# A change to a kernel

A Trainium2 kernel in raw Bass for eight cores. Each change is traced through the code before it is run; then its result is given, and at the end why.

## The inputs

From the reference program:

~~~python
kernel_name = 'mk_sandwich_d1_jaxref_1024_9f6f2f'
~~~

The reference program's inputs, by name, type and shape, before any split over the cores:

~~~text
L0_attn_x: float32 [8, 2048, 1024]
L0_attn_ln1_w: float32 [1024]
L0_attn_ln1_b: float32 [1024]
L0_attn_Wqk: float32 [256, 1024]
L0_attn_bqk: float32 [256]
L0_attn_Wv: float32 [2048, 1024]
L0_attn_bv: float32 [2048]
L0_attn_Wg: float32 [2048, 1024]
L0_attn_bg: float32 [2048]
L0_attn_Wo: float32 [1024, 2048]
L0_attn_bo: float32 [1024]
L0_attn_ln2_w: float32 [1024]
L0_attn_ln2_b: float32 [1024]
L0_attn_gamma: float32 [4, 256]
L0_attn_beta: float32 [4, 256]
L0_attn_pos_emb: float32 [65]
L0_ffn_W_fc: float32 [4096, 1024]
L0_ffn_b_fc: float32 [4096]
L0_ffn_A_fc: float32 [16, 1024]
L0_ffn_B_fc: float32 [4096, 16]
L0_ffn_W_proj: float32 [1024, 4096]
L0_ffn_b_proj: float32 [1024]
L0_ffn_A_proj: float32 [16, 4096]
L0_ffn_B_proj: float32 [1024, 16]
~~~

## The kernel

This version passes the check below. Parts that the changes do not touch are left out, as marked.

~~~python
import math
import numpy as np
import concourse.bass as bass
import concourse.mybir as mybir
from concourse.bass_utils import run_bass_kernel_spmd
F32 = mybir.dt.float32
BF16 = mybir.dt.bfloat16
AX = mybir.AxisListType.X
AF = mybir.ActivationFunctionType
OP = mybir.AluOpType
NCORES = 8
T = 2048
D = 1024
DQK = 256
E = 2048
FF = 4096
G = 64
NT = T // 128
ND = D // 128
NF = FF // 128
EPS = 1e-5
PI = math.pi
INV2PI = 1.0 / (2.0 * PI)
PI_LO = float(np.nextafter(np.float32(np.pi), np.float32(0.0)))
LORA_SCALING = 2.0
MAGIC = float(1.5 * 2 ** 23)
PORD = list(range(16, 20)) + list(range(24, 32)) + list(range(16)) + \
    list(range(20, 24))
HEAD_ORDER = (3, 0, 2, 1)
def proj_after(o1):
    return o1 >= 4 and o1 % 3 != 0
NP1 = sum(proj_after(o) for o in range(NF))
GATE_ORDER = [(g, k, e)
              for g, k in ((0, 0), (0, 1), (1, 0), (0, 2), (1, 1), (0, 3),
                           (1, 2), (1, 3), (2, 0), (2, 1), (2, 2), (2, 3),
                           (3, 0), (3, 1), (3, 2), (3, 3))
              for e in range(4)]
GATE_AT = {it: n for n, it in enumerate(GATE_ORDER)}
GATE_FILL = ((32, 34, 46), (46, 48, 59), (59, 61, 62), (62, 64, 64))
def gates_beside(k):
    if k == 0:
        return []
    return [(0, k - 1, e) for e in range(4)] + \
        ([(1, k - 2, e) for e in range(4)] if k > 1 else [])
def y_count(k, c):
    return c // 2 + 1 if k == 0 else 8 * k - 4 + c + 1
LN_STEPS = NT + 3
def ln_slots(i):
    return (0 if i < NT else 1 if i < NT + 2 else 2), min(max(i, 1), 3)
class Count:
    def __init__(self):
        self.n = 0
    def up(self):
        self.n += 1
        return 1
def build_nc():
    nc = bass.Bass("TRN2", target_bir_lowering=False)
    dr = lambda name, shape, dt, kind: nc.dram_tensor(name, shape, dt, kind=kind).ap()
    x_h = dr("x", [T, D], F32, "ExternalInput")
    wqk_h = dr("wqk", [128, 8 * DQK], F32, "ExternalInput")
    wv_h = dr("wv", [4, 128, 8 * 512], F32, "ExternalInput")
    wg_h = dr("wg", [4, 128, 8 * 512], F32, "ExternalInput")
# ... lines 63 to 76 left out
    scr_q = nc.dram_tensor("scr_q", [2, 128], F32, kind="Internal").ap()
    x2_scr = nc.dram_tensor("scr_x2", [T, D], BF16, kind="Internal").ap()
    KB = 1024
    RU = 16512
    RW = RU + 64 * KB
    RY = RW + 64 * KB
    RX = RY + 32 * KB
    RS = RX + 16 * KB
    RC = RS + 16 * KB
    def at(name, cols, dt, offset):
        return nc.alloc_sbuf_tensor_at(name, [128, cols], dt, offset=offset)
    U = at("U", 32768, BF16, RU)
    H = at("H", 32768, BF16, RU)
    TAB = at("TAB", 32768, BF16, RU)
    ZX = at("ZX", 32768, BF16, RU)
    ANG = at("ANG", 16384, F32, RU)
    TABv = TAB[:, :].rearrange("p (k s c) -> p k s c", k=4, s=16)
    ANGv = ANG[:, :].rearrange("p (k s c) -> p k s c", k=4, s=8)
    TURN = ANGv[:, :, 2, :]
    RND = ANGv[:, :, 3, :]
    M1 = TABv[:, 0:2, 15, :]
    M2 = TABv[:, 2:4, 15, :]
    def u_at(k, ei):
        return U[:, (k * 16 + ei) * 512:(k * 16 + ei + 1) * 512]
    def zx_at(t):
        i = t % 8
        o = ((i // 2) * 16 + 11 + 2 * (i % 2)) * 512
        return ZX[:, o:o + 1024]
    V = at("V", 8192, BF16, RW)
    WA = at("WA", 4096, BF16, RW + 16 * KB)
    WC = at("WC", 4096, BF16, RW + 24 * KB)
    LKT = at("LKT", 4096, BF16, RW + 32 * KB)
    WB = at("WB", 4096, BF16, RW + 40 * KB)
    LQ = at("LQ", 4096, BF16, RW + 48 * KB)
    ATT = at("ATT", 2048, BF16, RW + 56 * KB)
    LINKV = at("LINKV", 1024, BF16, RW + 60 * KB)
    WQK = at("WQK", 2048, BF16, RW + 60 * KB)
    XB = at("XB", 3 * 1024, BF16, RW)
    ZT = [at("ZT%d" % i, 1024, BF16, RW + o * KB)
          for i, o in enumerate((6, 8, 56))]
    OL = at("OL", 1024, BF16, RW + 10 * KB)
    Z2 = at("Z2", 2 * 1024, BF16, RW + 12 * KB)
    WF = WB
    WOL = at("WOL", 4096, BF16, RW + 32 * KB)
    WPJ = at("WPJ", 32 * 1024, BF16, RW)
    WPX = at("WPX", 4 * 1024, BF16, RX)
    WOX = at("WOX", 8 * 1024, BF16, RX)
    def wpj_at(f):
        if 20 <= f < 24:
            return WPX[:, (f - 20) * 1024:(f - 19) * 1024]
        return WPJ[:, f * 1024:(f + 1) * 1024]
    def wo_at(ei):
        if ei < 8:
            return WOX[:, ei * 1024:(ei + 1) * 1024]
        w = WC if ei < 12 else WOL
        return w[:, (ei % 4) * 1024:(ei % 4 + 1) * 1024]
    Y = at("Y", 16384, BF16, RY)
    OUT = at("OUT", 2 * 1024, F32, RY)
    X2T = at("X2T", 2 * 1024, BF16, RY + 8 * KB)
    def y_at(h, c, lo, n):
        o = (h * 8 + c) * 1024 + lo
        return Y[:, o:o + n]
    QK = at("QK", 2 * 1024, BF16, RX)
    UB = at("UB", 2 * 1024, BF16, RX + 4 * KB)
    LKF = at("LKF", 1024, BF16, RX + 8 * KB)
    QQ = at("QQ", 1024, BF16, RX + 10 * KB)
    QKK = at("QKK", 1024, BF16, RX + 12 * KB)
    SQ = at("SQ", 256, F32, RX + 14 * KB)
    BPJ = at("BPJ", 1024, BF16, RX + 8 * KB)
    APJ = at("APJ", 1024, BF16, RX + 10 * KB)
    BPJF = at("BPJF", 1024, F32, RX + 12 * KB)
    STG = at("STG", 4 * 1024, F32, RS)
    def stg_at(n):
        return STG[:, (n % 4) * 1024:(n % 4 + 1) * 1024]
    pos = [RC]
    def const(name, cols, dt):
        size = cols * (4 if dt == F32 else 2)
        t = at(name, cols, dt, pos[0])
        pos[0] += (size + 31) // 32 * 32
        return t
# ... lines 157 to 159 left out
    BRW = const("BRW", 1024, BF16)
    BV = at("BV", E, BF16, pos[0])
    BFCT = const("BFCT", 2048, BF16)
    AFC = const("AFC", 256, BF16)
    IDON = const("IDON", 256, BF16)
    IDENT = IDON[:, 0:128]
    ONES = IDON[:, 128:256]
    COLS = const("COLS", 146, F32)
    LN1W = COLS[:, 0:8]
    LN1B = COLS[:, 8:16]
    GAMT = COLS[:, 16:24]
    BETT = COLS[:, 24:32]
    BQK = COLS[:, 32:34]
    BGC = COLS[:, 34:50]
    BFCC = COLS[:, 50:82]
    BIAS64 = COLS[:, 82:146]
    PIDX = const("PIDX", 1, F32)
    FREQ = const("FREQ", 1, F32)
    HPI = const("HPI", 1, F32)
    EPSC = const("EPSC", 1, F32)
    E16 = const("E16", 1, F32)
    NE16 = const("NE16", 1, F32)
    PSC = const("PSC", 1, F32)
    ST6 = const("ST6", 4 * 12, F32)
    MV = const("MV", 2 * 8, F32)
    VR = const("VR", 2 * 4, F32)
    RV = const("RV", 2 * 4, F32)
    LA = const("LA", 2 * 4, F32)
    LB = const("LB", 2 * 4, F32)
    NM = const("NM", 2 * 4, F32)
    NHALF = const("NHALF", 4, F32)
    MXP = const("MXP", 64, F32)
    MXC = const("MXC", 2, F32)
    QS = const("QS", 8, F32)
    QS2 = const("QS2", 8, F32)
    FSC = at("FSC", 2 * 128, F32, RC + 4 * KB)
    T2P = at("T2P", 1024, BF16, RC)
    PP = [nc.alloc_psum_tensor("PP%d" % i, [128, 1024], F32) for i in range(4)]
    def ffn1_ps(h, o1):
        return PP[(o1 + 1) % 3 if h == 0 else o1 % 3]
    def bank(b):
        return PP[b // 2][:, (b % 2) * 512:(b % 2 + 1) * 512]
    sm = nc.alloc_semaphore
    ld_s = sm("ld_consts")
    brw_s = sm("ld_v_bias")
# ... lines 205 to 208 left out
    stg_s = [sm("staged%d" % i) for i in range(4)]
    wqk_s = sm("ld_wqk")
    wv_s = [sm("ld_wv%d" % i) for i in range(4)]
    wg_s = [sm("ld_wg%d" % i) for i in range(4)]
# ... lines 213 to 222 left out
    turn_s = sm("turns")
    rs_s = sm("rsqrt_done")
    ms_s = sm("memsets")
    yTmm_s = sm("yT_mm")
# ... lines 227 to 243 left out
    yev_s = sm("yT_out")
    tab_s = sm("sincos")
    qkev_s = sm("qk_out")
    vev_s = sm("v_out")
    gev_s = sm("gate_out")
# ... lines 249 to 259 left out
    ang_s = sm("angles")
    cosa_s = sm("cos_angles")
    xvar_s = sm("x_var")
    yd_s = sm("yT_out_vec")
# ... lines 264 to 266 left out
    lkev_s = sm("lkT_out")
    att_s = sm("att_done")
# ... lines 269 to 276 left out
    with nc.Block() as block:
        @block.sync
        def _(sp):
            for n in range(NT):
                if n >= 4:
                    sp.wait_ge(zdone_s, n - 3)
                sp.dma_start(out=stg_at(n), in_=x_h[n * 128:(n + 1) * 128, :]
                             ).then_inc(stg_s[n % 4], 16)
            for i in range(64):
                if i < 4:
# ... lines 287 to 290 left out
                sp.dma_start(out=stg_at(i), in_=src
                             ).then_inc(stg_s[i % 4], 16)
            def spread_max(r):
                sp.wait_ge(mxs_s, r + 1)
                sp.dma_start(out=scr_q[r:r + 1, :].rearrange("o p -> p o"),
                             in_=MXC[:, r:r + 1]).then_inc(qsc_s[r], 16)
                sp.wait_ge(qsc_s[r], 16)
                sp.dma_start(out=FSC[:, r * 128:(r + 1) * 128],
                             in_=scr_q[r:r + 1, :].broadcast_to([128, 128])
                             ).then_inc(qsc_s[r], 16)
            spread_max(0)
            for o1 in range(4):
                sp.wait_ge(mx_s, 61 + o1)
                sp.dma_start(out=stg_at(o1), in_=wfc_h[o1]
                             ).then_inc(stg_s[o1 % 4], 16)
            spread_max(1)
            order = [("f", o1) for o1 in range(4)]
# ... lines 308 to 313 left out
            for n in range(4, len(order)):
# ... lines 315 to 325 left out
                kind, i = order[n - 4]
                sp.wait_ge(q1_s if kind == "f" else q2_s, i + 1)
                kind, i = order[n]
                src = wfc_h[i % NF] if kind == "f" else wpj_h[PORD[i]]
                sp.dma_start(out=stg_at(n), in_=src
                             ).then_inc(stg_s[n % 4], 16)
            for nh in range(2):
                cols = slice(nh * 512, (nh + 1) * 512)
# ... lines 334 to 340 left out
        def _(g):
            def rstd(n, lo, hi):
                g.wait_ge(xvar_s, n + 1)
                g.tensor_tensor(out=RV[:, lo:hi], in0=VR[:, lo:hi],
                                in1=NHALF[:, 0:hi - lo], op=OP.pow
                                ).then_inc(rs_s, 1)
            g.iota(PIDX[:, :], [[1, 1]], channel_multiplier=1,
                   allow_small_or_imprecise_dtypes=True).then_inc(idx_s, 1)
            g.iota(RND, [[512, 4], [1, 512]], channel_multiplier=0,
                   allow_small_or_imprecise_dtypes=True).then_inc(idx_s, 1)
            g.memset(HPI[:, :], PI_LO / 2).then_inc(ms_s, 1)
            g.memset(EPSC[:, :], EPS).then_inc(ms_s, 1)
            g.memset(NHALF[:, :], -0.5).then_inc(ms_s, 1)
            for r in range(4):
                g.dma_start(out=BV[32 * r:32 * r + 1, :], in_=bv_h
                            ).then_inc(brw_s, 16)
            g.wait_ge(ang_s, 2)
            g.tensor_tensor(out=TURN, in0=TURN, in1=RND, op=OP.subtract
                            ).then_inc(turn_s, 1)
            g.wait_ge(ms_s, 3)
            rstd(0, 0, 2)
            g.wait_ge(stg_s[2], 16)
            g.dma_start(out=WQK[:, :], in_=wqk_h).then_inc(wqk_s, 16)
            g.dma_start(out=WA[:, :], in_=wv_h[0]).then_inc(wv_s[0], 16)
            rstd(1, 2, 4)
            g.memset(ATT[:, :], 0.0).then_inc(ms_s, 1)
            g.wait_ge(stg_s[2], 32)
            g.dma_start(out=WB[:, :], in_=wg_h[0]).then_inc(wg_s[0], 16)
            rstd(2, 4, 8)
            rstd(3, 0, 4)
            g.dma_start(out=WC[:, :], in_=wg_h[1]).then_inc(wg_s[1], 16)
            rstd(4, 4, 8)
            g.dma_start(out=LN2W[:, :], in_=ln2w_h).then_inc(ln2_s, 16)
            g.dma_start(out=LN2B[:, :], in_=ln2b_h).then_inc(ln2_s, 16)
            g.dma_start(out=AFC[:, :], in_=afc_h).then_inc(lor_s, 16)
            g.wait_ge(vmm_s, 16)
            g.dma_start(out=WA[:, :], in_=wv_h[1]).then_inc(wv_s[1], 16)
            g.wait_ge(gmm_s, GATE_AT[0, 3, 3] + 1)
            g.dma_start(out=WB[:, :], in_=wg_h[2]).then_inc(wg_s[2], 16)
            g.wait_ge(gmm_s, 32)
            g.dma_start(out=WC[:, :], in_=wv_h[2]).then_inc(wv_s[2], 16)
            g.wait_ge(vmm_s, 32)
            g.dma_start(out=WA[:, :], in_=wg_h[3]).then_inc(wg_s[3], 16)
            for r in range(2):
                g.dma_start(out=BRW[32 * r:32 * r + 1, :], in_=bo_h
                            ).then_inc(bo_s, 16)
            g.wait_ge(att_s, 4)
            g.wait_ge(rope_s, 16)
            g.wait_ge(gmm_s, 40)
            g.dma_start(out=WOX[:, 0:4096], in_=wo_h[0]).then_inc(wo_s, 16)
            g.wait_ge(gmm_s, 48)
            g.dma_start(out=WB[:, :], in_=wv_h[3]).then_inc(wv_s[3], 16)
            g.wait_ge(pamm_s, 24)
            g.dma_start(out=WOX[:, 4096:8192], in_=wo_h[1]).then_inc(wo_s, 16)
# ... lines 395 to 418 left out
            for i in range(3):
                g.wait_ge(st_s[i], 16 * len(range(i, NT, 3)))
            g.wait_ge(fmm_s, NF)
            for t in range(NT + 1):
# ... lines 423 to 435 left out
        def _(pe):
            def lk_transpose(r):
                pe.wait_ge(rope_s, 4 * r + 1)
                for c2 in range(2):
                    if r < 3:
                        pe.wait_ge(yev_s, y_count(r + 1, 6 + c2))
                    elif c2 == 0:
                        pe.wait_ge(att_s, r)
                    else:
                        pe.wait_ge(lkev_s, 2 * r)
                    for tt in range(4):
                        m = pe.matmul(bank(6 + c2)[:, tt * 128:(tt + 1) * 128],
                                      LKF[:, c2 * 512 + tt * 128:
                                          c2 * 512 + (tt + 1) * 128],
                                      IDENT, start=True, stop=True)
                    m.then_inc(lktmm_s, 1)
            def scores(r):
                pe.wait_ge(rope_s, 4 * r + 3)
                pe.wait_ge(lkev_s, 2 * r + 1)
                for p in range(4):
                    for c2 in range(2):
                        m = pe.matmul(bank(6)[:, p * 128:(p + 1) * 128],
                                      QKK[:, c2 * 512 + p * 128:
                                          c2 * 512 + (p + 1) * 128],
                                      QQ[:, c2 * 512 + p * 128:
                                         c2 * 512 + (p + 1) * 128],
                                      start=c2 == 0, stop=c2 == 1)
                m.then_inc(scmm_s, 1)
            def v_pair(gr, k, pr):
                w = (WA, WA, WC, WB)[gr]
                if pr == 0:
                    if k == 0:
                        pe.wait_ge(wv_s[gr], 16)
                        if gr:
                            pe.wait_ge(lkvev_s, 2 * gr)
                    if gr or k:
                        pe.wait_ge(vev_s, 16 * gr + 4 * k)
                    for tt in range(4):
                        rw = 32 * tt
                        pe.matmul(bank(tt), ONES[rw:rw + 1, :],
                                  BV[rw:rw + 1, gr * 512:(gr + 1) * 512],
                                  start=True, stop=False)
                for tt in (2 * pr, 2 * pr + 1):
                    for c in range(ND):
                        m = pe.matmul(
                            bank(tt),
                            y_at(k // 2, c, (k % 2) * 512 + tt * 128, 128),
                            w[:, c * 512:(c + 1) * 512],
                            start=False, stop=c == ND - 1)
                    m.then_inc(vmm_s, 1)
            def gate_item(gr, k, e):
                w = (WB, WC, WB, WA)[gr]
                if k == 0 and e == 0:
                    pe.wait_ge(wg_s[gr], 16)
                ng = GATE_AT[gr, k, e]
                if ng in (0, 1, 4, 5, 12, 13):
                    pe.wait_ge(qkev_s, {0: 4, 4: 6, 12: 8}[ng - e] - 1 + e)
                else:
                    pe.wait_ge(gev_s, ng - 1)
                for c in range(ND):
                    m = pe.matmul(
                        bank(4 + ng % 2),
                        w[:, c * 512 + e * 128:c * 512 + (e + 1) * 128],
                        y_at(k // 2, c, (k % 2) * 512, 512),
                        start=c == 0, stop=c == ND - 1)
                m.then_inc(gmm_s, 1)
            def gate_chunk(gr, k):
                for e in range(4):
                    gate_item(gr, k, e)
            def linkv(gr):
                pe.wait_ge(vev_s, 16 * (gr + 1))
                if gr == 0:
                    pe.wait_ge(lkev_s, 8)
                for m2 in range(2):
                    for t in range(NT):
                        m = pe.matmul(bank(m2),
                                      LKT[:, t * DQK + m2 * 128:
                                          t * DQK + (m2 + 1) * 128],
                                      V[:, t * 512:(t + 1) * 512],
                                      start=t == 0, stop=t == NT - 1)
                    m.then_inc(lkvmm_s, 1)
            def attend(gr, k, e0):
                for e in (e0, e0 + 1):
                    n = 16 * gr + 4 * k + e
                    ps = bank(6 + n % 2)
                    if n == 0:
                        pe.wait_ge(att_s, 4)
                        pe.wait_ge(rope_s, 16)
                    elif n >= 2:
# ... lines 525 to 541 left out
            def wo_tile(t):
                if t % 4 == 0:
                    pe.wait_ge(gt_s, 48 + 4 * (t // 4 + 1))
                if t == 2:
                    pe.wait_ge(gev_s, 64)
                elif t >= 3:
                    pe.wait_ge(zev_s, t - 2)
# ... lines 549 to 564 left out
            def y_transpose0():
                for tt in range(4):
                    pe.wait_ge(zdone_s, tt + 1)
                    for c in range(ND):
                        m = pe.matmul(bank(c)[:, tt * 128:(tt + 1) * 128],
                                      zx_at(tt)[:, c * 128:(c + 1) * 128],
                                      IDENT, start=True, stop=True)
                        if tt == 3:
                            m.then_inc(yTmm_s, 1)
            def y_transpose(k, c):
                b = 4 + c % 4 if k == 1 else 6 + c % 2
                if c == 0:
                    pe.wait_ge(zdone_s, 4 * k + 4)
                if k == 1:
                    if c < 2:
                        pe.wait_ge(qkev_s, c + 1)
                    elif c >= 4:
                        pe.wait_ge(yev_s, y_count(1, c - 4))
                elif c >= 2:
                    pe.wait_ge(yev_s, y_count(k, c - 2))
                elif c == 0:
                    pe.wait_ge(att_s, k - 1)
                else:
                    pe.wait_ge(lkev_s, 2 * k - 2)
                for tt in range(4):
                    m = pe.matmul(
                        bank(b)[:, tt * 128:(tt + 1) * 128],
                        zx_at(4 * k + tt)[:, c * 128:(c + 1) * 128],
                        IDENT, start=True, stop=True)
                m.then_inc(yTmm_s, 1)
            def qk_chunk(k):
                pe.wait_ge(yev_s, y_count(k, 7))
                if k == 0:
                    pe.wait_ge(yd_s, 4)
                    pe.wait_ge(wqk_s, 16)
                for qc in range(2):
                    if k >= 2:
                        pe.wait_ge(gev_s, (3, 11)[k - 2] + qc)
                    for c in range(ND):
                        m = pe.matmul(bank(4 + qc),
                                      WQK[:, c * 256 + qc * 128:
                                          c * 256 + (qc + 1) * 128],
                                      y_at(k // 2, c, (k % 2) * 512, 512),
                                      start=c == 0, stop=c == ND - 1)
                    m.then_inc(qkmm_s, 1)
            pe.wait_ge(ld_s, 32)
            y_transpose0()
            for k in range(4):
                if k:
                    lk_transpose(k - 1)
                qk_chunk(k)
                if k:
                    scores(k - 1)
                else:
                    pe.wait_ge(brw_s, 64)
                v_pair(0, k, 0)
                v_pair(0, k, 1)
                items = gates_beside(k)
                for n, it in enumerate(items):
                    gate_item(*it)
                    if k < 3:
                        for c in range(n * 8 // len(items),
                                       (n + 1) * 8 // len(items)):
                            y_transpose(k + 1, c)
                if k == 0:
                    for c in range(ND):
                        y_transpose(1, c)
            lk_transpose(3)
            gate_chunk(0, 3)
            scores(3)
            gate_chunk(1, 2)
            gate_chunk(1, 3)
            for gr in range(4):
                g0, g1, g2 = GATE_FILL[gr]
                linkv(gr)
# ... lines 640 to 667 left out
            def lora1(h):
                for nh in range(2):
                    for c in range(ND):
                        for j in range(4):
                            m = pe.matmul(
                                PP[3][32 * j:32 * j + 32,
                                      nh * 512:(nh + 1) * 512],
                                AFC[:, c * 32:(c + 1) * 32],
                                y_at(h, c, nh * 512, 512),
                                start=c == 0, stop=c == ND - 1)
                m.then_inc(t1mm_s, 1)
# ... lines 679 to 725 left out
            def ffn2_step(ps, i, f, first):
                for nh in range(2):
                    pe.matmul(ps[:, nh * 512:(nh + 1) * 512],
                              H[:, f * 1024 + i * 128:
                                f * 1024 + (i + 1) * 128],
                              wpj_at(f)[:, nh * 512:(nh + 1) * 512],
                              start=first, stop=False)
            def ffn2_halves(ps, i):
                for nh in range(2):
                    cols = slice(nh * 512, (nh + 1) * 512)
                    for f in range(NF):
                        pe.matmul(ps[:, cols],
                                  H[:, f * 1024 + i * 128:
                                    f * 1024 + (i + 1) * 128],
                                  wpj_at(f)[:, cols], start=f == 0,
                                  stop=False)
                    m = pe.matmul(ps[:, cols], T2P[:, i * 128:(i + 1) * 128],
                                  BPJ[:, cols], start=False, stop=True)
                    m.then_inc(f2mm_s if nh else f2h_s, 1)
            def ffn2_end(ps, i):
                for nh in range(2):
                    m = pe.matmul(ps[:, nh * 512:(nh + 1) * 512],
                                  T2P[:, i * 128:(i + 1) * 128],
                                  BPJ[:, nh * 512:(nh + 1) * 512],
                                  start=False, stop=True)
                m.then_inc(f2mm_s, 1)
# ... lines 752 to 803 left out
        def _(a):
# ... lines 805 to 812 left out
            a.wait_ge(ld_s, 32)
            def head(r, j):
                hidx = HEAD_ORDER[j]
                n = 4 * r + j
                if n >= 2:
                    a.wait_ge(rope_s, n - 1)
                if j == 0:
                    a.wait_ge(qkev_s, 2 * r + 2)
                for c2 in range(2):
                    q = (r % 2) * 1024 + c2 * 512
                    o = (n % 2) * 1024 + c2 * 512
                    a.activation(out=UB[:, o:o + 512], in_=QK[:, q:q + 512],
                                 func=ident,
                                 bias=BETT[:, 4 * c2 + hidx:4 * c2 + hidx + 1],
                                 scale=GAMT[:, 4 * c2 + hidx:
                                            4 * c2 + hidx + 1]
                                 ).then_inc(ub_s, 1)
            def v_out(gr, k):
                for tt in range(4):
                    n = 16 * gr + 4 * k + tt
                    a.wait_ge(vmm_s, n + 1)
                    t = 4 * k + tt
                    a.activation(out=V[:, t * 512:(t + 1) * 512],
                                 in_=bank(tt), func=AF.Silu
                                 ).then_inc(vev_s, 1)
            def gate_out(gr, k, e):
                n = GATE_AT[gr, k, e]
                a.wait_ge(gmm_s, n + 1)
                ei = 4 * gr + e
                a.activation(out=u_at(k, ei), in_=bank(4 + n % 2),
                             func=AF.Silu, bias=BGC[:, ei:ei + 1]
                             ).then_inc(gev_s, 1)
            def y_out(k, c):
                a.wait_ge(yTmm_s, 8 * k + c + 1)
                b = c if k == 0 else 4 + c % 4 if k == 1 else 6 + c % 2
                a.activation(out=y_at(k // 2, c, (k % 2) * 512, 512),
                             in_=bank(b), func=ident,
                             bias=LN1B[:, c:c + 1], scale=LN1W[:, c:c + 1]
                             ).then_inc(yev_s, 1)
            def qk_out(k):
                for qc in range(2):
                    a.wait_ge(qkmm_s, 2 * k + qc + 1)
                    q = (k % 2) * 1024 + qc * 512
                    a.activation(out=QK[:, q:q + 512], in_=bank(4 + qc),
                                 func=AF.Silu, bias=BQK[:, qc:qc + 1]
                                 ).then_inc(qkev_s, 1)
            a.wait_ge(turn_s, 1)
            a.activation(out=TABv[:, :, 9, :], in_=TURN, func=AF.Sin,
                         scale=2 * PI_LO).then_inc(tab_s, 1)
            for c in range(0, ND, 2):
                y_out(0, c)
            a.wait_ge(ms_s, 1)
            a.wait_ge(cosa_s, 1)
            for sl in (8, 10):
                a.activation(out=TABv[:, :, sl, :], in_=RND, func=AF.Sin,
                             bias=HPI[:, :], scale=-2 * PI_LO
                             ).then_inc(tab_s, 1)
            for k in range(4):
                qk_out(k)
                head(k, 0)
                head(k, 1)
                v_out(0, k)
                if k == 0:
                    head(0, 2)
                    for c in range(ND):
                        y_out(1, c)
                    head(0, 3)
                items = gates_beside(k)
                for n, it in enumerate(items):
                    gate_out(*it)
                    if n in (1, 3):
                        head(k, 2 + n // 2)
                    if k < 3:
                        for c in range(n * 8 // len(items),
                                       (n + 1) * 8 // len(items)):
                            y_out(k + 1, c)
            for n in range(20, 32):
                gate_out(*GATE_ORDER[n])
            for gr in range(4):
                for m2 in range(2):
                    a.wait_ge(lkvmm_s, 2 * gr + m2 + 1)
                    a.activation(out=LINKV[:, m2 * 512:(m2 + 1) * 512],
# ... lines 895 to 941 left out
            def h_out(h, o1):
                n = h * NF + o1
                a.wait_ge(fmm_s, n + 1)
                ps = ffn1_ps(h, o1)
                a.activation(out=H[:, o1 * 1024:(o1 + 1) * 1024],
                             in_=ps[:, :], func=AF.Gelu,
                             bias=BFCC[:, o1:o1 + 1], scale=QS[:, 3:4]
                             ).then_inc(hev_s, 1)
            def lora1_out(h):
                a.wait_ge(t1mm_s, h + 1)
                a.activation(out=T1[:, :], in_=PP[3][:, :], func=ident,
                             scale=QS[:, 5:6]).then_inc(t1ev_s, 1)
            def lora2_out(h):
                a.wait_ge(t2mm_s, h + 1)
                a.activation(out=T2P[:, :], in_=PP[3][:, :], func=ident,
                             bias=E16[:, :], scale=QS2[:, 5:6]
                             ).then_inc(t2ev_s, 1)
# ... lines 959 to 1005 left out
        def _(v):
# ... lines 1007 to 1009 left out
            def stats(lo, hi, st, mv):
                v.bn_stats(out=ST6[:, st * 12:st * 12 + 6], in_=lo
                           ).then_inc(dv, k_dv.up())
                v.bn_stats(out=ST6[:, st * 12 + 6:st * 12 + 12], in_=hi
                           ).then_inc(dv, k_dv.up())
                v.wait_ge(dv, k_dv.n)
                v.bn_aggr(out=mv, in_=ST6[:, st * 12:st * 12 + 12]
                          ).then_inc(dv, k_dv.up())
            def stage_wait():
                n = staged[0]
                staged[0] += 1
                v.wait_ge(stg_s[n % 4], 16 * (n // 4 + 1))
                return stg_at(n)
            def x_stats(k, t0, t1, n, lo=0):
                par = k % 2
                mv3 = MV[:, par * 8:par * 8 + 8].rearrange(
                    "p (t s) -> p t s", s=2)
                for tt in range(t0, t1):
                    x = stage_wait()
                    stats(x[:, 0:512], x[:, 512:1024], tt, mv3[:, tt, :])
                if n is not None:
                    o = par * 4
                    v.wait_ge(dv, k_dv.n)
                    v.tensor_scalar(out=VR[:, o + lo:o + t1],
                                    in0=mv3[:, lo:t1, 1],
                                    scalar1=1.0 + EPS, scalar2=EPS * EPS,
                                    op0=OP.mult, op1=OP.add
                                    ).then_inc(xvar_s, 1)
            def x_norm(k, t0, t1, n):
                par = k % 2
                o = par * 4
                v.wait_ge(rs_s, n + 1)
                if k >= 2 and t0 == 0:
                    v.wait_ge(yTmm_s, 8 * (k - 1))
                for tt in range(t0, t1):
                    m = MV[:, par * 8 + 2 * tt:par * 8 + 2 * tt + 1]
                    v.tensor_scalar(out=zx_at(4 * k + tt),
                                    in0=stg_at(4 * k + tt), scalar1=m,
                                    scalar2=RV[:, o + tt:o + tt + 1],
                                    op0=OP.subtract, op1=OP.mult
                                    ).then_inc(zdone_s, 1)
            def y_out0(c):
                v.wait_ge(yTmm_s, c + 1)
                v.tensor_scalar(out=y_at(0, c, 0, 512), in0=bank(c),
                                scalar1=LN1W[:, c:c + 1],
                                scalar2=LN1B[:, c:c + 1],
                                op0=OP.mult, op1=OP.add).then_inc(yd_s, 1)
            def angles():
                v.wait_ge(idx_s, 2)
                v.wait_ge(freq_s, 1)
                v.tensor_scalar(out=TURN, in0=RND, scalar1=FREQ[:, 0:1],
                                scalar2=INV2PI, op0=OP.mult, op1=OP.mult
                                ).then_inc(ang_s, 1)
                v.wait_ge(ang_s, 1)
                v.tensor_scalar(out=RND, in0=TURN, scalar1=MAGIC,
                                scalar2=MAGIC, op0=OP.add, op1=OP.subtract
                                ).then_inc(ang_s, 1)
            def cos_angles():
                v.wait_ge(turn_s, 1)
                v.scalar_tensor_tensor(out=RND, in0=TURN, scalar=0.25,
                                       in1=TURN, op0=OP.is_ge,
                                       op1=OP.subtract).then_inc(cosa_s, 1)
            def rope(r, j, d0, d1):
                n = 4 * r + j
# ... lines 1074 to 1088 left out
            sq3 = SQ[:, :].rearrange("p (c k) -> p c k", c=4)
            def rotate(r, j):
                if r == 0 and j == 0:
                    v.wait_ge(tab_s, 3)
                if j == 0:
                    if r:
                        v.wait_ge(lktmm_s, 2 * r)
                    rope(r, 0, LKF[:, 0:512], LKF[:, 512:1024])
                elif j == 1:
                    if r:
                        v.wait_ge(scmm_s, r)
                    rope(r, 1, QQ[:, 0:512], QQ[:, 512:1024])
                elif j == 2:
                    rope(r, 2, QKK[:, 0:512], QKK[:, 512:1024])
                else:
                    rope(r, 3, LQ[:, r * 512:(r + 1) * 512],
                         LQ[:, T + r * 512:T + (r + 1) * 512])
            def lk_out(r):
                for c2 in range(2):
                    v.wait_ge(lktmm_s, 2 * r + c2 + 1)
                    v.tensor_copy(
                        out=LKT3[:, 4 * r:4 * r + 4, c2 * 128:(c2 + 1) * 128],
                        in_=bank(6 + c2).rearrange("p (t k) -> p t k", t=4)
                    ).then_inc(lkev_s, 1)
            def attention(r):
                v.wait_ge(scmm_s, r + 1)
                at3 = ATT[:, r * 512:(r + 1) * 512].rearrange(
                    "p (c k) -> p c k", c=4)
                for hf in range(2):
                    q = slice(64 * hf, 64 * hf + 64)
                    b3 = COLS[q, 82:146].unsqueeze(1).broadcast_to([64, 4, 64])
                    v.scalar_tensor_tensor(
                        out=sq3[q, :, :], in0=pc3[q, :, 64 * hf:64 * hf + 64],
                        scalar=1.0 / G, in1=b3, op0=OP.mult, op1=OP.add
                    ).then_inc(dv, k_dv.up())
                v.wait_ge(dv, k_dv.n)
                v.scalar_tensor_tensor(
                    out=at3[0:64, :, 0:64], in0=sq3[0:64, :, :], scalar=0.0,
                    in1=sq3[0:64, :, :], op0=OP.max, op1=OP.mult
                ).then_inc(dv, k_dv.up())
                v.scalar_tensor_tensor(
                    out=at3[64:128, :, 64:128], in0=sq3[64:128, :, :],
                    scalar=0.0, in1=sq3[64:128, :, :], op0=OP.max,
                    op1=OP.mult).then_inc(att_s, 1)
            def maxes(n):
                for _ in range(n):
                    i = n_max[0]
                    n_max[0] += 1
                    w = stage_wait()
                    v.tensor_reduce(out=MXP[:, i:i + 1], in_=w, axis=AX,
                                    op=OP.max, apply_absolute_value=True
                                    ).then_inc(mx_s, 1)
                    if i % 32 == 31:
                        r = i // 32
                        v.wait_ge(mx_s, i + 1)
                        v.tensor_reduce(out=MXC[:, r:r + 1],
                                        in_=MXP[:, 32 * r:32 * r + 32],
                                        axis=AX, op=OP.max
                                        ).then_inc(mxs_s, 1)
            def gated(gr, k, e0):
                for e in (e0, e0 + 1):
                    n = 16 * gr + 4 * k + e
                    u = u_at(k, 4 * gr + e)
                    v.wait_ge(pamm_s, n + 1)
                    v.wait_ge(gev_s, GATE_AT[gr, k, e] + 1)
                    v.tensor_tensor(out=u, in0=bank(6 + n % 2), in1=u,
                                    op=OP.mult).then_inc(gt_s, 1)
# ... lines 1156 to 1178 left out
            def quantise(qsl, dst, done_s):
                w = stage_wait()
                v.tensor_scalar(out=w, in0=w, scalar1=qsl[:, 2:3],
                                scalar2=MAGIC, op0=OP.mult, op1=OP.add
                                ).then_inc(dv, k_dv.up())
                v.wait_ge(dv, k_dv.n)
                v.tensor_single_scalar(out=dst, in_=w, scalar=MAGIC,
                                       op=OP.subtract).then_inc(done_s, 1)
            def quant_fc(n):
                if n >= 4:
                    v.wait_ge(fmain_s, n - 3)
                quantise(QS, WF[:, (n % 4) * 1024:(n % 4 + 1) * 1024], q1_s)
            def quant_pj(i):
                if i == 0:
                    v.wait_ge(womm_s, NT)
                if i == 8:
                    v.wait_ge(olnev_s, NT)
                if i == 12:
                    v.wait_ge(womm_s, NT)
                    v.wait_ge(y2t_s, 16 * NT)
                    for b in range(3):
                        v.wait_ge(st_s[b], 16 * len(range(b, NT, 3)))
                quantise(QS2, wpj_at(PORD[i]), q2_s)
            def ln_small(o, lo, hi, mv3):
                v.wait_ge(dv, k_dv.n)
                v.tensor_scalar(out=VR[:, o + lo:o + hi],
                                in0=mv3[:, lo:hi, 1], scalar1=1.0, scalar2=EPS,
                                op0=OP.mult, op1=OP.add
                                ).then_inc(dv, k_dv.up())
                v.tensor_single_scalar(out=NM[:, o + lo:o + hi],
                                       in_=mv3[:, lo:hi, 0], scalar=-1.0,
                                       op=OP.mult).then_inc(dv, k_dv.up())
                v.wait_ge(dv, k_dv.n)
                v.reciprocal(out=RV[:, o + lo:o + hi], in_=VR[:, o + lo:o + hi]
                             ).then_inc(lnv_s, 1)
# ... lines 1214 to 1271 left out
            def final_add(t):
                v.wait_ge(x2l_s[t % 2], 16 * (t // 2 + 1))
                for j, (lo, n) in enumerate(
                        ((0, 1024),) if t < NT - 1 else
                        ((0, 512), (512, 512))):
                    at_o = (t % 2) * 1024 + lo
                    v.wait_ge(ofin_s, t + 1 + j)
                    v.tensor_add(out=OUT[:, at_o:at_o + n],
                                 in0=OUT[:, at_o:at_o + n],
                                 in1=X2T[:, at_o:at_o + n]
                                 ).then_inc(out_s, 1)
# ... lines 1283 to 1287 left out
            x_norm(0, 2, 4, 1)
            v.wait_ge(ld_s, 32)
            for c in range(1, ND, 2):
                y_out0(c)
            cos_angles()
            v.tensor_single_scalar(out=E16[:, :], in_=PIDX[:, :], scalar=16.0,
                                   op=OP.is_equal).then_inc(dv, k_dv.up())
            v.wait_ge(dv, k_dv.n)
            v.tensor_scalar(out=NE16[:, :], in0=E16[:, :], scalar1=-1.0,
                            scalar2=1.0, op0=OP.mult, op1=OP.add
                            ).then_inc(dv, k_dv.up())
            v.wait_ge(ms_s, 4)
            x_stats(1, 0, 2, None)
            rotate(0, 0)
            x_stats(1, 2, 4, 2)
            rotate(0, 1)
            x_norm(1, 0, 4, 2)
            rotate(0, 2)
            rotate(0, 3)
            for k in range(1, 4):
                lk_out(k - 1)
                if k < 3:
                    x_stats(k + 1, 0, 4, k + 2)
                attention(k - 1)
                if k < 3:
                    x_norm(k + 1, 0, 4, k + 2)
                for j in range(4):
                    rotate(k, j)
                    if k == 3:
                        maxes(2)
            lk_out(3)
            attention(3)
            maxes(6)
# ... lines 1321 to 1379 left out
    def by_group(w):
        wt = np.asarray(w).T.reshape(8, 128, 4, 512)
        return ct(wt.transpose(2, 1, 0, 3).reshape(4, 128, 4096))
# ... lines 1383 to 1430 left out
def kernel(**inputs):
    in_maps = _prep_inputs(inputs)
    nc = build_nc()
    res = run_bass_kernel_spmd(nc, in_maps, core_ids=list(range(NCORES)))
    out = np.stack([np.asarray(r["out"]) for r in res.results], axis=0)
    return out.astype(np.float32)
~~~

## The check

Each version is built for the chip and then run in the instruction-level simulator with its race detector on. The run must end, and the outputs must be finite and agree with the reference within bounds. A version can fail by a data race, a semaphore race, a deadlock, NaN or inf, wrong values, a read of memory that it has not written, or a refusal by the build. The simulator fills memory that was never written with NaN and refuses most reads of bytes that still belong to an earlier tile.

## Change 1, to the kernel above

~~~diff
--- before.py
+++ after.py
@@ -31,19 +31,16 @@
     return o1 >= 4 and o1 % 3 != 0
 NP1 = sum(proj_after(o) for o in range(NF))
 GATE_ORDER = [(g, k, e)
-              for g, k in ((0, 0), (0, 1), (1, 0), (0, 2), (1, 1), (0, 3),
+              for g, k in ((0, 0), (0, 1), (1, 0), (1, 1), (0, 2), (0, 3),
                            (1, 2), (1, 3), (2, 0), (2, 1), (2, 2), (2, 3),
                            (3, 0), (3, 1), (3, 2), (3, 3))
               for e in range(4)]
 GATE_AT = {it: n for n, it in enumerate(GATE_ORDER)}
 GATE_FILL = ((32, 34, 46), (46, 48, 59), (59, 61, 62), (62, 64, 64))
 def gates_beside(k):
-    if k == 0:
-        return []
-    return [(0, k - 1, e) for e in range(4)] + \
-        ([(1, k - 2, e) for e in range(4)] if k > 1 else [])
+    return GATE_ORDER[8 * (k - 1):8 * k] if k else []
 def y_count(k, c):
-    return c // 2 + 1 if k == 0 else 8 * k - 4 + c + 1
+    return 4 * k + c // 2 + 1 if k < 2 else 8 * k - 8 + c + 1
 LN_STEPS = NT + 3
 def ln_slots(i):
     return (0 if i < NT else 1 if i < NT + 2 else 2), min(max(i, 1), 3)
@@ -351,25 +348,27 @@
             g.memset(HPI[:, :], PI_LO / 2).then_inc(ms_s, 1)
             g.memset(EPSC[:, :], EPS).then_inc(ms_s, 1)
             g.memset(NHALF[:, :], -0.5).then_inc(ms_s, 1)
+            g.wait_ge(ang_s, 2)
+            g.tensor_tensor(out=TURN[:, 3:4, :], in0=TURN[:, 3:4, :],
+                            in1=RND[:, 3:4, :], op=OP.subtract
+                            ).then_inc(turn_s, 1)
+            g.dma_start(out=WQK[:, :], in_=wqk_h).then_inc(wqk_s, 16)
+            g.dma_start(out=WA[:, :], in_=wv_h[0]).then_inc(wv_s[0], 16)
+            g.wait_ge(ms_s, 3)
+            rstd(0, 0, 2)
             for r in range(4):
                 g.dma_start(out=BV[32 * r:32 * r + 1, :], in_=bv_h
                             ).then_inc(brw_s, 16)
-            g.wait_ge(ang_s, 2)
-            g.tensor_tensor(out=TURN, in0=TURN, in1=RND, op=OP.subtract
-                            ).then_inc(turn_s, 1)
-            g.wait_ge(ms_s, 3)
-            rstd(0, 0, 2)
-            g.wait_ge(stg_s[2], 16)
-            g.dma_start(out=WQK[:, :], in_=wqk_h).then_inc(wqk_s, 16)
-            g.dma_start(out=WA[:, :], in_=wv_h[0]).then_inc(wv_s[0], 16)
             rstd(1, 2, 4)
+            g.wait_ge(stg_s[1], 32)
+            g.dma_start(out=WB[:, :], in_=wg_h[0]).then_inc(wg_s[0], 16)
+            rstd(2, 4, 6)
+            rstd(3, 6, 8)
             g.memset(ATT[:, :], 0.0).then_inc(ms_s, 1)
-            g.wait_ge(stg_s[2], 32)
-            g.dma_start(out=WB[:, :], in_=wg_h[0]).then_inc(wg_s[0], 16)
-            rstd(2, 4, 8)
-            rstd(3, 0, 4)
+            g.wait_ge(stg_s[3], 32)
             g.dma_start(out=WC[:, :], in_=wg_h[1]).then_inc(wg_s[1], 16)
-            rstd(4, 4, 8)
+            rstd(4, 0, 4)
+            rstd(5, 4, 8)
             g.dma_start(out=LN2W[:, :], in_=ln2w_h).then_inc(ln2_s, 16)
             g.dma_start(out=LN2B[:, :], in_=ln2b_h).then_inc(ln2_s, 16)
             g.dma_start(out=AFC[:, :], in_=afc_h).then_inc(lor_s, 16)
@@ -437,8 +436,8 @@
             def lk_transpose(r):
                 pe.wait_ge(rope_s, 4 * r + 1)
                 for c2 in range(2):
-                    if r < 3:
-                        pe.wait_ge(yev_s, y_count(r + 1, 6 + c2))
+                    if r < 2:
+                        pe.wait_ge(yev_s, y_count(r + 2, 6 + c2))
                     elif c2 == 0:
                         pe.wait_ge(att_s, r)
                     else:
@@ -488,8 +487,8 @@
                 if k == 0 and e == 0:
                     pe.wait_ge(wg_s[gr], 16)
                 ng = GATE_AT[gr, k, e]
-                if ng in (0, 1, 4, 5, 12, 13):
-                    pe.wait_ge(qkev_s, {0: 4, 4: 6, 12: 8}[ng - e] - 1 + e)
+                if ng in (0, 1, 8, 9, 16, 17):
+                    pe.wait_ge(qkev_s, {0: 4, 8: 6, 16: 8}[ng - e] - 1 + e)
                 else:
                     pe.wait_ge(gev_s, ng - 1)
                 for c in range(ND):
@@ -578,14 +577,20 @@
                 if k == 1:
                     if c < 2:
                         pe.wait_ge(qkev_s, c + 1)
+                    elif c >= 4 and c % 2:
+                        pe.wait_ge(yd_s, 4 + (c - 4) // 2 + 1)
                     elif c >= 4:
                         pe.wait_ge(yev_s, y_count(1, c - 4))
                 elif c >= 2:
                     pe.wait_ge(yev_s, y_count(k, c - 2))
+                elif k == 2 and c == 0:
+                    pe.wait_ge(yev_s, y_count(1, 6))
+                elif k == 2:
+                    pe.wait_ge(yd_s, 8)
                 elif c == 0:
-                    pe.wait_ge(att_s, k - 1)
+                    pe.wait_ge(att_s, 1)
                 else:
-                    pe.wait_ge(lkev_s, 2 * k - 2)
+                    pe.wait_ge(lkev_s, 2)
                 for tt in range(4):
                     m = pe.matmul(
                         bank(b)[:, tt * 128:(tt + 1) * 128],
@@ -594,12 +599,13 @@
                 m.then_inc(yTmm_s, 1)
             def qk_chunk(k):
                 pe.wait_ge(yev_s, y_count(k, 7))
+                if k < 2:
+                    pe.wait_ge(yd_s, 4 * k + 4)
                 if k == 0:
-                    pe.wait_ge(yd_s, 4)
                     pe.wait_ge(wqk_s, 16)
                 for qc in range(2):
                     if k >= 2:
-                        pe.wait_ge(gev_s, (3, 11)[k - 2] + qc)
+                        pe.wait_ge(gev_s, 8 * (k - 1) - 1 + qc)
                     for c in range(ND):
                         m = pe.matmul(bank(4 + qc),
                                       WQK[:, c * 256 + qc * 128:
@@ -609,31 +615,35 @@
                     m.then_inc(qkmm_s, 1)
             pe.wait_ge(ld_s, 32)
             y_transpose0()
-            for k in range(4):
-                if k:
-                    lk_transpose(k - 1)
+            qk_chunk(0)
+            pe.wait_ge(brw_s, 64)
+            v_pair(0, 0, 0)
+            v_pair(0, 0, 1)
+            for c in range(ND):
+                y_transpose(1, c)
+            for k in range(1, 4):
+                if k > 1:
+                    lk_transpose(k - 2)
                 qk_chunk(k)
-                if k:
-                    scores(k - 1)
-                else:
-                    pe.wait_ge(brw_s, 64)
+                if k > 1:
+                    scores(k - 2)
                 v_pair(0, k, 0)
                 v_pair(0, k, 1)
-                items = gates_beside(k)
-                for n, it in enumerate(items):
+                for n, it in enumerate(gates_beside(k)):
                     gate_item(*it)
-                    if k < 3:
-                        for c in range(n * 8 // len(items),
-                                       (n + 1) * 8 // len(items)):
-                            y_transpose(k + 1, c)
-                if k == 0:
-                    for c in range(ND):
-                        y_transpose(1, c)
+                    if k < 3 and n >= 4:
+                        y_transpose(k + 1, 2 * n - 8)
+                        y_transpose(k + 1, 2 * n - 7)
+            lk_transpose(2)
+            gate_item(*GATE_ORDER[24])
+            scores(2)
+            gate_item(*GATE_ORDER[25])
             lk_transpose(3)
-            gate_chunk(0, 3)
+            for n in range(26, 29):
+                gate_item(*GATE_ORDER[n])
             scores(3)
-            gate_chunk(1, 2)
-            gate_chunk(1, 3)
+            for n in range(29, 32):
+                gate_item(*GATE_ORDER[n])
             for gr in range(4):
                 g0, g1, g2 = GATE_FILL[gr]
                 linkv(gr)
@@ -856,6 +866,7 @@
                     a.activation(out=QK[:, q:q + 512], in_=bank(4 + qc),
                                  func=AF.Silu, bias=BQK[:, qc:qc + 1]
                                  ).then_inc(qkev_s, 1)
+            a.wait_ge(ang_s, 3)
             a.wait_ge(turn_s, 1)
             a.activation(out=TABv[:, :, 9, :], in_=TURN, func=AF.Sin,
                          scale=2 * PI_LO).then_inc(tab_s, 1)
@@ -867,27 +878,35 @@
                 a.activation(out=TABv[:, :, sl, :], in_=RND, func=AF.Sin,
                              bias=HPI[:, :], scale=-2 * PI_LO
                              ).then_inc(tab_s, 1)
-            for k in range(4):
+            qk_out(0)
+            head(0, 0)
+            head(0, 1)
+            v_out(0, 0)
+            for c in range(0, ND, 2):
+                y_out(1, c)
+            for k in range(1, 4):
                 qk_out(k)
-                head(k, 0)
-                head(k, 1)
+                if k == 1:
+                    head(0, 2)
+                    head(0, 3)
                 v_out(0, k)
-                if k == 0:
-                    head(0, 2)
-                    for c in range(ND):
-                        y_out(1, c)
-                    head(0, 3)
-                items = gates_beside(k)
-                for n, it in enumerate(items):
+                for n, it in enumerate(gates_beside(k)):
                     gate_out(*it)
-                    if n in (1, 3):
-                        head(k, 2 + n // 2)
-                    if k < 3:
-                        for c in range(n * 8 // len(items),
-                                       (n + 1) * 8 // len(items)):
-                            y_out(k + 1, c)
-            for n in range(20, 32):
+                    if k > 1 and n in (1, 3):
+                        head(k - 1, 2 + n // 2)
+                    if k < 3 and n >= 4:
+                        y_out(k + 1, 2 * n - 8)
+                        y_out(k + 1, 2 * n - 7)
+                    if n in (6, 7):
+                        head(k, n - 6)
+            gate_out(*GATE_ORDER[24])
+            head(3, 0)
+            gate_out(*GATE_ORDER[25])
+            head(3, 1)
+            for n in range(26, 32):
                 gate_out(*GATE_ORDER[n])
+                if n in (27, 29):
+                    head(3, 2 + (n - 27) // 2)
             for gr in range(4):
                 for m2 in range(2):
                     a.wait_ge(lkvmm_s, 2 * gr + m2 + 1)
@@ -1048,9 +1067,10 @@
                                     scalar2=RV[:, o + tt:o + tt + 1],
                                     op0=OP.subtract, op1=OP.mult
                                     ).then_inc(zdone_s, 1)
-            def y_out0(c):
-                v.wait_ge(yTmm_s, c + 1)
-                v.tensor_scalar(out=y_at(0, c, 0, 512), in0=bank(c),
+            def y_out_vec(k, c):
+                v.wait_ge(yTmm_s, 8 * k + c + 1)
+                v.tensor_scalar(out=y_at(0, c, k * 512, 512),
+                                in0=bank(4 + c % 4 if k else c),
                                 scalar1=LN1W[:, c:c + 1],
                                 scalar2=LN1B[:, c:c + 1],
                                 op0=OP.mult, op1=OP.add).then_inc(yd_s, 1)
@@ -1064,7 +1084,12 @@
                 v.tensor_scalar(out=RND, in0=TURN, scalar1=MAGIC,
                                 scalar2=MAGIC, op0=OP.add, op1=OP.subtract
                                 ).then_inc(ang_s, 1)
+                v.wait_ge(ang_s, 2)
+                v.tensor_tensor(out=TURN[:, 0:3, :], in0=TURN[:, 0:3, :],
+                                in1=RND[:, 0:3, :], op=OP.subtract
+                                ).then_inc(ang_s, 1)
             def cos_angles():
+                v.wait_ge(ang_s, 3)
                 v.wait_ge(turn_s, 1)
                 v.scalar_tensor_tensor(out=RND, in0=TURN, scalar=0.25,
                                        in1=TURN, op0=OP.is_ge,
@@ -1288,7 +1313,7 @@
             x_norm(0, 2, 4, 1)
             v.wait_ge(ld_s, 32)
             for c in range(1, ND, 2):
-                y_out0(c)
+                y_out_vec(0, c)
             cos_angles()
             v.tensor_single_scalar(out=E16[:, :], in_=PIDX[:, :], scalar=16.0,
                                    op=OP.is_equal).then_inc(dv, k_dv.up())
@@ -1296,25 +1321,38 @@
             v.tensor_scalar(out=NE16[:, :], in0=E16[:, :], scalar1=-1.0,
                             scalar2=1.0, op0=OP.mult, op1=OP.add
                             ).then_inc(dv, k_dv.up())
+            x_stats(1, 0, 2, 2)
+            x_norm(1, 0, 2, 2)
+            x_stats(1, 2, 4, 3, 2)
+            x_norm(1, 2, 4, 3)
+            for c in range(1, ND, 2):
+                y_out_vec(1, c)
+            rotate(0, 0)
+            rotate(0, 1)
+            x_stats(2, 0, 4, 4)
+            rotate(0, 2)
+            x_norm(2, 0, 4, 4)
+            rotate(0, 3)
+            x_stats(3, 0, 4, 5)
+            x_norm(3, 0, 4, 5)
             v.wait_ge(ms_s, 4)
-            x_stats(1, 0, 2, None)
-            rotate(0, 0)
-            x_stats(1, 2, 4, 2)
-            rotate(0, 1)
-            x_norm(1, 0, 4, 2)
-            rotate(0, 2)
-            rotate(0, 3)
-            for k in range(1, 4):
-                lk_out(k - 1)
-                if k < 3:
-                    x_stats(k + 1, 0, 4, k + 2)
-                attention(k - 1)
-                if k < 3:
-                    x_norm(k + 1, 0, 4, k + 2)
-                for j in range(4):
-                    rotate(k, j)
-                    if k == 3:
-                        maxes(2)
+            lk_out(0)
+            rotate(1, 0)
+            attention(0)
+            for j in range(1, 4):
+                rotate(1, j)
+            lk_out(1)
+            rotate(2, 0)
+            attention(1)
+            maxes(2)
+            for j in range(1, 4):
+                rotate(2, j)
+                maxes(2)
+            lk_out(2)
+            rotate(3, 0)
+            attention(2)
+            for j in range(1, 4):
+                rotate(3, j)
             lk_out(3)
             attention(3)
             maxes(6)
~~~

### Trace

1. Hunks in order.
   - GATE_ORDER swaps (0,2) and (1,1); `gates_beside` becomes slices of 8; `y_count` is renumbered.
   - Pool: the TURN subtract is limited to k-group 3, WQK/WA loads move earlier, rstd is numbered 0 to 5, and the waits before WB and WC change.
   - PE: waits of lk_transpose (banks 6, 7), gate_item (4, 5), y_transpose and qk_chunk change, and the loop is rebuilt with scores and lk_transpose one chunk later.
   - ACT: `ang_s` 3 is added, and the placement of y_out, head and gate_out changes (QK, UB, `ub_s`).
   - DVE: `y_out_vec` is added, as are a TURN subtract for groups 0 to 2 and a new order of stats, norm, rotate, attention and maxes.

2. TURN split. Pool writes `TURN[:, 3:4, :]` after `ang_s` 2. DVE writes `TURN[:, 0:3, :]` after the same value and raises it to 3. The sine on ACT waits for `ang_s` 3 and `turn_s` 1. `cos_angles` overwrites RND only after both too, so Pool's read of RND is finished. Disjoint groups, all ordered.

3. Pool loads and rstd. WQK (RW+60 KB) and WA (RW+16 KB) have no earlier user, so the dropped `stg_s[2]` wait was only pacing. `stg_s[1]` 32 needs load 5, gated by zdone 2; `stg_s[3]` 32 needs load 7, gated by zdone 4. Both are reached by x_norm(0). x_stats(1,0,2,2) writes VR[4:6] and matches rstd(2,4,6). x_stats(1,2,4,3,2) writes VR[6:8] and matches rstd(3,6,8). Chunks 2 and 3 use n=4 over 0:4 and n=5 over 4:8. The ATT memset is fourth on `ms_s`, and DVE waits for 4 before attention(0).

4. y counts. ACT gives 4 increments for k=0, 4 for k=1, then 8 each. y_count(1,6)=8, y_count(2,0)=9, y_count(2,7)=16, y_count(3,0)=17, y_count(3,7)=24. All agree. y_transpose(1,5) waits for yd 5, which is `y_out_vec(1, 1)` on bank 5; c=7 waits for yd 6, which is c=3 on bank 7. y_transpose(2,0) waits for yev 8 (bank 6, ACT), and c=1 for yd 8 (bank 7, DVE).

5. Banks 4 and 5. Gates 0, 1 wait for qkev 3, 4; gates 8, 9 for 5, 6; gates 16, 17 for 7, 8. qk_chunk(2) waits for gev 7, 8 (gates 6, 7) and qk_chunk(3) for 15, 16. Each names the last reader of its bank.

6. Banks 6 and 7. lk_transpose(0) waits for yev 15, 16; lk_transpose(1) for 23, 24. lk_transpose(2) waits for att 2 and lkev 4, lk_transpose(3) for att 3 and lkev 6. y_transpose(3,0) waits for att 1, c=1 for lkev 2. Evacuations precede reuse.

7. Weights. (0,3,3) is index 23, so WB is reloaded at gmm 24, after all gr-0 gates. WC is reloaded at 32, after (1,3). Gates of k=3 read y chunks 2 and 3, covered by qk_chunk(3)'s yev 24.

8. ZX slots. x_norm(2) rewrites the slots of tiles 0 to 3 after yTmm 8, x_norm(3) those of tiles 4 to 7 after yTmm 16. U slots 4 to 7 (gr 1) lie over TURN and RND; RND's last readers are the ACT sines issued earlier, after cosa, and TURN's last readers, the slot-9 sine and `cos_angles`, come before them. No conflict is visible.

9. Is there a cycle? Up to rotate(0,3) DVE needs head(0,3), which follows qk_out(1), needing yev 8 and yd 8; `y_out_vec(1, c)` stands before rotate(0,0). x_norm(3) needs yTmm 16 and `rs_s` 6. head(1,0) needs rope 3 and head(1,1) rope 4, both before lk_out(0). head(2,0) needs rope 7, from rotate(1,2), whose head(1,2) is emitted at n=1. This runs on.

10. ACT heads, listed by running the loop.
    - Before the loop: (0,0), (0,1).
    - k=1: (0,2), (0,3), then at n=6, 7 (1,0), (1,1).
    - k=2: n=1, 3 gives (1,2), (1,3); n=6, 7 gives (2,0), (2,1).
    - k=3: n=1, 3 gives (2,2), (2,3); n=6, 7 gives (3,0), (3,1), because `if n in (6, 7):` carries no bound on k, unlike `if k < 3 and n >= 4:`.
    - After the loop: `gate_out(*GATE_ORDER[24])`, `head(3, 0)`, `gate_out(*GATE_ORDER[25])`, `head(3, 1)`, then (3,2), (3,3).
    
    So (3,0) and (3,1) are emitted twice: 18 heads against 16 rotations.

11. Does the first pair stall? head(3,0) waits for rope 11 (rotate(2,2)) and head(3,1) for rope 12 (rotate(2,3)). Both rotations need heads (2,2), (2,3), scmm 2 and maxes, all available earlier. It proceeds.

12. Is the second head(3,0) ordered against the reader of UB half 0? Its n is 12, so `a.wait_ge(rope_s, n - 1)` asks for 11, already met. It writes UB[0:1024]. The first copy has already raised `ub_s` to 26, so rope n=12 on DVE may be consuming that half. That rope stands behind lk_out(2) and `v.wait_ge(lktmm_s, 2 * r)` = 6, met by lk_transpose(2). The duplicate stands behind gate_out(24), gmm 25, the PE item just after lk_transpose(2). Nothing waits for rope_s 13 before the duplicate writes. The read on DVE and the write on ACT are unordered. The engines run in parallel and are ordered only through semaphores, as the Trainium skill's architecture overview says.

13. Same for the second head(3,1): it waits for rope 12, while rope n=13 reads the other half and would need 14.

14. Further effect: `ub_s` stands at 30 after the duplicate head(3,0), the value that head(3,2) should produce. If rope waits by count, rope 14 could take half 0 with head 0's scale, and head(3,2)'s write, waiting for only rope 13, would overlap that read. The body of rope is left out, so its exact wait is unknown, but head's own rope_s wait shows that UB is what it consumes.

15. DVE tail: maxes totals 2+6+6=14, as before. rotate(3,0) waits for lktmm 6, rotate(3,1) for scmm 3; both are supplied by PE without needing later ACT heads. No deadlock arises from the extra heads.

16. Left out in part: _prep_inputs, attend, ffn1, final, final_out, ln_step, lora2, rope, scales, wo_tile; nothing is assumed of them beyond rope reading its half of UB and raising `rope_s` once per rotation.

17. Weighing: renumbered counts, banks and weights hold. The repeated heads give an unordered ACT write and DVE read of UB on every build; wrong values from the shifted `ub_s` count would come after. The forecast is a data race on UB.

Verdict before the run: it fails with a data race (chance of passing: 4 in 100).

### Result

The version failed with a data race.

~~~text
RaceCondition: Single-core race (core 0)
WRITE(UB_71) without proper synchronization with prior op READ(UB_71) which is DVE instruction #156, but this WRITE is only synchronized with DVE instructions through #150.
Prior Instruction I-7157 : DVE TensorTensor out=[dt.bfloat16@TAB_45_set+24064:[[32768, 128], [8192, 2], [1, 512]]] in=[dt.bfloat16@UB_71_set:[[2048, 128], [1, 1024]], dt.bfloat16@TAB_45_set+29184:[[32768, 128], [1, 1024]]] op=AluOpType.mult  update:S[dve_step]++1
Current Instruction I-6234 : ACT Activation out=[dt.bfloat16@UB_71_set:[[2048, 128], [1, 512]]] in=[dt.bfloat16@QK_70_set+1024:[[2048, 128], [1, 512]], dt.float32@COLS_88_set+27:[[146, 128], [1, 1]], dt.float32@COLS_88_set+19:[[146, 128], [1, 1]], 0] func=ActivationFunctionType.Identity  update:S[head_affine]++1
  Fi
~~~

## Trying a fix

Steps 10 and 12 found it: I-6234 is the early `head(3, 0)` (QK+1024, COLS+19), synchronized through DVE #150 while #156 reads UB. The k=3 copies must go. They likely masked a cycle: `scores(3)` needs `lk_out(3)`, behind `rotate(3, 3)`, whose head follows `gate_out` 29, behind `scores(3)`.

~~~diff
--- before.py
+++ after.py
@@ -898,5 +898,5 @@
                         y_out(k + 1, 2 * n - 8)
                         y_out(k + 1, 2 * n - 7)
-                    if n in (6, 7):
+                    if k < 3 and n in (6, 7):
                         head(k, n - 6)
             gate_out(*GATE_ORDER[24])
@@ -906,6 +906,6 @@
             for n in range(26, 32):
                 gate_out(*GATE_ORDER[n])
-                if n in (27, 29):
-                    head(3, 2 + (n - 27) // 2)
+                if n in (26, 28):
+                    head(3, 2 + (n - 26) // 2)
             for gr in range(4):
                 for m2 in range(2):
~~~

The bound leaves 16 heads for 16 rotations, so each write to a UB half waits for its last reader and `ub_s` ends at 32. Moving the last two heads behind gates 26 and 28 places both before `scores(3)` on PE; they wait only for `rope_s` 13 and 14, which `lk_transpose(2)` and `scores(2)` already allow. The remaining risk is a fault in left-out waits or in the weight staging, which the early race hid. Chance of passing: 88 in 100.

The patched version passed the check.

The run confirms the two hunks together; neither was tested alone, and the patched version was not run on a chip. The patch cures the fault, giving up the k=3 overlap and the later places of `head(3, 2)` and `head(3, 3)`. "the early `head(3, 0)`" is false: the racing write is the second. The read in the message takes `TAB`+29184, which is slot 9 of table group 3, so it belongs to a rope of r = 3, and the early copy comes before that read and feeds it. "must go" is too strong: dropping the tail copies also removes the duplicates. `head(0, 0)` and `head(0, 1)` wait for no reader. The masking rests on rope's left-out wait.

## Why change 1 failed

A UB half may be rewritten only after its rope is waited for; the rule comes from `a.wait_ge(rope_s, n - 1)` in head and from the message. Before the change each head was emitted once, in the order of the rotations, so that wait named the last reader of its half. The early `head(3, 0)` feeds the read; the one after the loop races with it.

The second rule is that a head must not stand on ACT behind a gate that PE issues after work needing that head's rotation. With single heads, `head(3, 3)` behind gate 29 would likely close that ring through `scores(3)`. This was not run, and rope's wait is left out.

On a chip the racing write stores the same bytes again, since QK, scale and bias are unchanged. The harm comes from `ub_s`: the duplicate brings it from 28 to 30, the count `head(3, 2)` should produce, so rope 14 would likely use head 0's data (rope's wait is left out; not run).

The trace in hindsight. The forecast was right and by the real cause. Step 10 decided it by listing the emitted heads; step 12 named the very pair in the message. The counts of steps 10 to 12, 14 and 15 recompute, as does index 23 for gate (0,3,3) in step 7.

Step 12 did not note that the duplicate writes equal bytes. Step 14 rested on rope's unseen wait and said so. Step 15 looked for a deadlock only with the extra heads in place; it did not ask whether `head(3, 3)` behind gate 29 stands once they are gone. The repeated heads of steps 13 and 14 are absent from the patched version. Its pass in the simulator also supports the renumbered waits of steps 3 to 8, which the patch leaves alone.

To carry over. When a software pipeline is shifted and its tail peeled out of the loop, list every item the loop emits in its last trip together with the tail, and check that no item is emitted twice by mistake and that each buffer write is ordered after the last read of what its slot held. Then check the tail again for cycles with the duplicates gone.
